# A change to a kernel

A Trainium2 kernel in raw Bass. Each change is traced through the code before it is run; then its result is given, and at the end why.

## The inputs

The reference program's inputs, by name, type and shape:

~~~text
x: float32 [8, 256, 128]
ctx_1024: float32 [8, 256, 128]
mask_BxSxS2_bf1: bool [8, 256, 256]
L0_attn_mem: float32 [64, 128]
L0_attn_wq: float32 [128, 128]
L0_attn_wk: float32 [128, 128]
L0_attn_wv: float32 [128, 128]
L0_attn_wo: float32 [128, 128]
L0_attn_w1: float32 [512, 128]
L0_attn_b1: float32 [512]
L0_attn_w2: float32 [128, 512]
L0_attn_b2: float32 [128]
L0_attn_lin1: float32 [128, 128]
L0_attn_lin2: float32 [128, 128]
L0_attn_alpha: float32 []
L0_attn_theta: float32 []
L0_xattn_wq: float32 [128, 128]
L0_xattn_bq: float32 [128]
L0_xattn_wk: float32 [128, 128]
L0_xattn_bk: float32 [128]
L0_xattn_wv: float32 [128, 128]
L0_xattn_bv: float32 [128]
L0_xattn_wo: float32 [128, 128]
L0_xattn_bo: float32 [128]
L0_ffn_router_w: float32 [8, 128]
L0_ffn_w1: float32 [8, 128, 512]
L0_ffn_w2: float32 [8, 512, 128]
L1_attn_W_Q: float32 [128, 128]
L1_attn_W_K: float32 [128, 128]
L1_attn_W_V: float32 [128, 128]
L1_xattn_igate_w: float32 [8, 384]
L1_xattn_igate_b: float32 [8]
L1_xattn_fgate_w: float32 [8, 384]
L1_xattn_fgate_b: float32 [8]
L1_xattn_out_w: float32 [128]
L1_ffn_gate_w: float32 [8, 128]
L1_ffn_gate_b: float32 [8]
L1_ffn_expert_w: float32 [8, 128, 128]
L1_ffn_expert_b: float32 [8, 128]
~~~

## The kernel

This version passes the check below. Parts that the changes do not touch are left out, as marked.

~~~python
from contextlib import ExitStack
import concourse.bass as bass
from concourse import mybir
F32 = mybir.dt.float32
BF16 = mybir.dt.bfloat16
U8 = mybir.dt.uint8
U32 = mybir.dt.uint32
ALU = mybir.AluOpType
ACT = mybir.ActivationFunctionType
AX = mybir.AxisListType
P = 128
B, S, D = 8, 256, 128
NB = 2
STEPS = B // NB
T = NB * S
NC = T // P
QC = S // P
M = 64
KW = M + S
HID = 512
FC = HID // P
# ... lines 22 to 31 left out
class Signal:
    def __init__(self, sem, per=1, primed=0, extra=0):
        self.sem, self.per, self.primed, self.extra = sem, per, primed, extra
    def count(self, step):
        return self.per + (self.extra if is_first(step) else 0)
    def at(self, step, n=None):
        n = self.count(step) if n is None else n
        return self.sem, self.before(step)[1] + n
    def before(self, step):
        return self.sem, step * self.per + self.primed + (0 if is_first(step) else self.extra)
    def prime(self, eng):
        eng.sem_inc(self.sem, self.primed)
def is_first(step):
    return isinstance(step, int) and step == 0
# ... lines 46 to 66 left out
def decoder_kernel(nc, a, out, parts_dram):
    with ExitStack() as ctx:
        def sb(name, shape, dt=F32, scope=ctx):
            return scope.enter_context(nc.sbuf_tensor(name, shape, dt))
        def signal(name, per=1, primed=0, extra=0):
            return Signal(ctx.enter_context(nc.semaphore(name)), per, primed, extra)
        bank = [ctx.enter_context(nc.psum_tensor(f"bank{i}", [P, 512], F32)) for i in range(8)]
# ... lines 74 to 77 left out
        w1T = sb("w1T", [P, HID])
        w2 = sb("w2", [P, HID])
        w2T = sb("w2T", [P, FC, P])
        w1T_new = sb("w1T_new", [P, HID])
        w2T_new = sb("w2T_new", [P, FC, P])
        b1 = sb("b1", [P, FC])
        b1_new = sb("b1_new", [P, FC])
        b2 = sb("b2", [P, 1])
        b2_new = sb("b2_new", [P, 1])
        rate = sb("rate", [P, 5])
        router = sb("router", [P, E])
        moe_w1 = sb("moe_w1", [P, E, HID])
# ... lines 90 to 94 left out
        gates_w = sb("gates_w", [P, NB, 3, 32 + NB * H2])
# ... lines 96 to 103 left out
        ones = sb("ones", [P, P])
# ... lines 105 to 114 left out
        vT_all = sb("vT_all", [P, STEPS * T])
# ... lines 116 to 120 left out
        zeros_made = signal("zeros_made", 6)
        masks_made = signal("masks_made", 11)
        sums_zero = signal("sums_zero")
        dve_pro = signal("dve_pro", 3)
        xin_loaded = signal("xin_loaded", 16)
        xtok_loaded = signal("xtok_loaded", 16)
        mem_qk = signal("mem_qk")
        mem_q_done = signal("mem_q_done")
        mem_k_done = signal("mem_k_done")
        qk_ready = signal("qk_ready")
        v_ready = signal("v_ready")
        q_copied = signal("q_copied", 1)
        v_copied = signal("v_copied", 6)
        k_copied = signal("k_copied", 2)
        k_copied_too = signal("k_copied_too", 2)
        NU = NB * QC
        scores_a = signal("scores_a", NU, extra=1)
        max_a = signal("max_a", NU, extra=1)
        exp_a = signal("exp_a", NU, extra=1)
        norm_a = signal("norm_a", NU, extra=1)
        pT_a = signal("pT_a", NU, extra=1)
        pTa_copied = signal("pTa_copied", NU, extra=1)
        pTb_copied = signal("pTb_copied", NU, extra=1)
        pv_a = signal("pv_a", NU, extra=1)
        oT_copied = signal("oT_copied", 1, extra=1)
        swa_ready = signal("swa_ready", 1, extra=1)
        vT_copied = signal("vT_copied", 1, extra=1)
        zT_a = signal("zT_a", FC, extra=1)
        z_copied = signal("z_copied", FC)
        hT_a = signal("hT_a", FC, extra=FC)
        pred_a = signal("pred_a", 1)
        e_ready = signal("e_ready", 1)
        eT_tr = signal("eT_tr", 1)
        etok_copied = signal("etok_copied", 1, extra=1)
        zd_ready = signal("zd_ready", NC, extra=1)
# ... lines 156 to 162 stand in the diff
        upd_pe = signal("upd_pe")
        upd_dve = signal("upd_dve")
        updated = signal("updated")
        SR = 2 * DH1 * len(TERMS)
        q_stack = sb("q_stack", [SR, H1 // 2, T], BF16)
        k_stack = sb("k_stack", [SR, H1 // 2, 2, T], BF16)
        v_aug = sb("v_aug", [P, NC, H1, 32])
        neg_max = sb("neg_max", [96, 2, S], BF16)
        seen = sb("seen", [P, E])
        kpad2 = sb("kpad2", [P, H2, T])
        v2_aug = sb("v2_aug", [P, NC, H2, 32])
        ones16 = sb("ones16", [NB * H2, S])
        neg_pm = sb("neg_pm", [96, S], BF16)
        fb_parts = sb("fb_parts", [96, E * P], BF16)
        b_x_loaded = signal("b_x_loaded", 32)
        ctxT_loaded = signal("ctxT_loaded", 16)
        ctx_tok_loaded = signal("ctx_tok_loaded", 16)
        kpad2_loaded = signal("kpad2_loaded", 16 * H2)
        masks_loaded = signal("masks_loaded", 32)
        x_in_used = signal("x_in_used")
        zT_b = signal("zT_b", FC)
        hT_b = signal("hT_b", FC)
        out_mem = signal("out_mem")
        memT_ready = signal("memT_ready")
        lin1 = signal("lin1")
        lin_ready = signal("lin_ready")
        g_ready = signal("g_ready", 2)
        merged = signal("merged")
        merged_tr = signal("merged_tr")
        var_h = signal("var_h")
        rstd_h = signal("rstd_h")
        x_norm_h = signal("x_norm_h", NC)
        x_tr_h = signal("x_tr_h")
        xt_h = signal("xt_h")
        LN = 5
# ... lines 198 to 264 left out
        DEEP = 3
        eu_ready = signal("eu_ready", MU)
        decay_ready = signal("decay_ready", MU)
        c_ready = signal("c_ready", MU)
        pv2_ready = signal("pv2_ready", NB * 2)
        o5_copied = signal("o5_copied", NB)
        o5_tr = signal("o5_tr", NB)
        var2_ready = signal("var2_ready")
        rstd2_ready = signal("rstd2_ready")
        pooled_ready = signal("pooled_ready")
        rep_ready = signal("rep_ready")
        fl_ready = signal("fl_ready")
        fmax_ready = signal("fmax_ready")
        fe_ready = signal("fe_ready")
        f_units = [(2 * cc + c, half) for cc in range(NC // 2) for half in range(2) for c in range(2)]
        FU = len(f_units)
        f_ready = signal("f_ready", FU)
        f_act = signal("f_act", FU, primed=1)
        f_added = signal("f_added", FU // 2)
        out_saved = signal("out_saved", 16, primed=32)
        fb_ready = signal("fb_ready")
        r_zero = signal("r_zero")
        dve_last = signal("dve_last", 4)
        dve_b = signal("dve_b", 119)
        dve_h = signal("dve_h", 5)
        pool_b = signal("pool_b", 2)
        scope_a = ExitStack()
        xin = sb("xin", [P, NB, KW], scope=scope_a)
        xtok = sb("xtok", [P, NC + 1, P], scope=scope_a)
        qT_mem = sb("qT_mem", [P, M], scope=scope_a)
        kpad = sb("kpad", [P, H0, NB, KW], scope=scope_a)
        stats = sb("stats", [P, 2, 16], scope=scope_a)
        oT = sb("oT", [P, T + M], scope=scope_a)
        vT_mem = sb("vT_mem", [P, M], scope=scope_a)
        eT = sb("eT", [P, T + M], scope=scope_a)
# ... lines 300 to 307 stand in the diff
        b1_parts = sb("b1_parts", [96, HID], BF16, scope=scope_a)
        stage = ExitStack()
        qT = sb("qT", [P, T], scope=stage)
        vtok = sb("vtok", [P, NB, 3, P], scope=stage)
        probs = sb("probs", [P, 2, H0, KB], scope=stage)
        probsT_a = sb("probsT_a", [P, 2, H0 * P], scope=stage)
        probsT_b = sb("probsT_b", [WIN, 2, H0 * P], scope=stage)
        stage.close()
        stage = ExitStack()
        th = sb("th", [P, 2, HID], scope=stage)
        ht = sb("ht", [P, 2, HID], scope=stage)
        sl = sb("sl", [P, 2, HID], scope=stage)
        dz = sb("dz", [P, 2, HID], scope=stage)
        stage.close()
        scope_a.close()
        scope_b = ExitStack()
        x_in = sb("x_in", [P, NC, P], scope=scope_b)
        xT_in = sb("xT_in", [P, T], scope=scope_b)
        X = sb("X", [P, NC, P], scope=scope_b)
        XT = sb("XT", [P, T], scope=scope_b)
        Y = sb("Y", [P, NC, P], scope=scope_b)
        R = sb("R", [P, NC, P], scope=scope_b)
        bn = sb("bn", [P, NC, 6], scope=scope_b)
        mv = sb("mv", [P, NC, 2], scope=scope_b)
        deviation = sb("deviation", [P, NC], scope=scope_b)
        rstd = sb("rstd", [P, NC], scope=scope_b)
        ctxT = sb("ctxT", [P, T], scope=scope_b)
        ctx_tok = sb("ctx_tok", [P, NC, P], scope=scope_b)
        mask_q = sb("mask_q", [P, NC, S], U8, scope=scope_b)
        mask_k = sb("mask_k", [P, NC, S], U8, scope=scope_b)
        add_q = sb("add_q", [P, NC, S], scope=scope_b)
        add_k = sb("add_k", [P, NC, S], BF16, scope=scope_b)
        q_parts = sb("q_parts", [P, 3, T], BF16, scope=scope_b)
        k_parts = sb("k_parts", [P, 3, T], BF16, scope=scope_b)
        rec = sb("rec", [P, QC, H1], scope=scope_b)
# ... lines 343 to 380 left out
        stage = ExitStack()
        aq = sb("aq", [P, T], scope=stage)
        ak = sb("ak", [P, T], scope=stage)
        av = sb("av", [P, NC, P], scope=stage)
        ap = sb("ap", [P, NB, 3, P], scope=stage)
        apT = sb("apT", [P, NB, 3 * P], scope=stage)
        ast = sb("ast", [P, 4, NC], scope=stage)
        stage.close()
        stage = ExitStack()
        gi, gf, gl, cs, ga, pm, gm = (hT[0:NB * H2, k, half * S:(half + 1) * S] for k in range(FC) for half in range(2) if (k, half) != (FC - 1, 1))
        pb2 = sb("pb2", [NB * H2, S], BF16, scope=stage)
        a_col = sb("a_col", [P, NC, H2], scope=stage)
        em_col = sb("em_col", [P, NC, H2], scope=stage)
        decay = sb("decay", [P, DEEP, S + P], scope=stage)
        cT = sb("cT", [P, 2, 4, S + P], scope=stage)
        o5 = add_q[:].rearrange("p (b g) s -> p b g s", b=NB)
        den = sb("den", [P, NC, H2], scope=stage)
        hh = o_tok[:].rearrange("p c (h d) -> p c h d", d=DH2)
        hm = sb("hm", [P, 2, NC * H2], scope=stage)
        hrs = sb("hrs", [P, NC * H2], scope=stage)
        gl_act = cT[:].rearrange("p g j s -> p (g j s)")[:, 0:2048].rearrange("p (n f) -> p n f", n=4)
        stage.close()
        stage = ExitStack()
        fb_row = sb("fb_row", [1, 1, E * P], scope=stage)
        fb_m = sb("fb_m", [1, E * P], BF16, scope=stage)
        stage.close()
        scope_b.close()
        block = ctx.enter_context(nc.Block())
        units = [(b, c) for b in range(NB) for c in range(QC)] + [(0, None)]
        def chunks(i):
            return NC + (1 if is_first(i) else 0)
        def s_banks(u):
            return (bank[5], bank[6]) if u % 2 == 0 else (bank[0], bank[2])
        v_banks = (bank[4], bank[7])
        def down_bank(e, c):
# ... lines 416 to 422 stand in the diff
            return ((bank[4], bank[6]), (bank[5], bank[7]), (bank[0], bank[1]))[n % DEEP]
        def k_bank(n):
            return bank[6 + n % 2] if n < 20 else bank[4 + n % 4]
        first_w = [(w[n][:], a[n]) for n in square[:3]] + [
            (xin[:, 0, 0:M], a["L0_attn_memT"]),
            (xin[:, 1, 0:M], a["L0_attn_memT"]),
        ]
        loads_w = [(w[n][:], a[n]) for n in square[3:]] + [
            (w1T[:], a["L0_attn_w1T"]), (w2[:], a["L0_attn_w2"]),
            (w2T[:], a["L0_attn_w2T"].rearrange("(k p) d -> p k d", p=P)),
            (b1[:], a["L0_attn_b1_cols"]),
            (b2[:], a["L0_attn_b2"].unsqueeze(1)),
            (b1_row[:], a["L0_attn_b1"].unsqueeze(0)),
            (rate[:, 0:1], a["L0_attn_alpha"].partition_broadcast(P)),
            (rate[:, 1:2], a["L0_attn_theta"].partition_broadcast(P)),
            (xtok[0:M, NC, :], a["L0_attn_mem"]),
        ]
        late_w = [
            (router[:], a["L0_ffn_router_wT"]),
            (moe_w1[:], a["L0_ffn_w1"].rearrange("e d f -> d e f")),
            (moe_w2[:], a["L0_ffn_w2"].rearrange("e (k p) d -> p e k d", p=P)),
            (x_bq[:], a["L0_xattn_bq"].unsqueeze(1)), (x_bk[:], a["L0_xattn_bk"].unsqueeze(1)),
            (x_bv_rows[:], a["L0_xattn_bv"].partition_broadcast(P)),
            (x_bo_rows[:], a["L0_xattn_bo"].partition_broadcast(P)),
            (out_w_rows[:], a["L1_xattn_out_w"].partition_broadcast(P)),
            (ffn_gw[:], a["L1_ffn_gate_wT"]),
            (ffn_gb_rows[:], a["L1_ffn_gate_b"].partition_broadcast(P)),
            (ffn_w[:], a["L1_ffn_expert_wT"]),
            (ffn_b[:], a["L1_ffn_expert_b"].rearrange("e o -> (e o)").unsqueeze(0)),
        ]
        for row, gate_name in ((0, "igate"), (32, "fgate")):
            for b in range(NB):
                r = slice(row + H2 * b, row + H2 * (b + 1))
                late_w.append((gates_b[r, :], a[f"L1_xattn_{gate_name}_b"].unsqueeze(1)))
                late_w.append((gates_w[:, b, :, r], a[f"L1_xattn_{gate_name}_wT"].rearrange("(j p) e -> p j e", p=P)))
# ... lines 458 to 461 left out
        def _(sp):
# ... lines 463 to 473 left out
            sp.wait_ge(*sums_zero.at(0))
            for dst, src in late_w:
                sp.dma_start(dst, src).then_inc(late_loaded.sem, 16)
            with sp.Fori(0, STEPS - 1) as i:
                sp.wait_ge(*zd_ready.before(i + 1))
                load_xin(i + 1)
                sp.wait_ge(*grads_ready.before(i + 1))
# ... lines 481 to 539 left out
            with sp.Fori(0, STEPS - 1) as i:
                during(i, True)
            during(STEPS - 1, False)
            sp.wait_ge(*out_saved.before(STEPS))
        @block.gpsimd
        def _(pool):
            def select(made, tile, op, fill, base, pattern, channel):
                made.link(pool.affine_select(out=tile, in_=tile, compare_op=op, fill=fill, base=base,
                                             pattern=pattern, channel_multiplier=channel))
            made = Chain(pool, zeros_made, 0)
            made.link(pool.memset(kpad[:], 0.0))
            pool.memset(ident[:], 0.0)
            pool.memset(window[:], 0.0)
            made.link(pool.memset(mem_mask[:], 0.0))
            select(made, ident[:], ALU.not_equal, 1.0, 0, [[-1, P]], 1)
            select(made, mem_mask[:], ALU.is_ge, NEG, 0, [[-1, M]], 1)
            select(made, window[:], ALU.is_gt, NEG, 0, [[1, KB]], -1)
            select(made, window[:], ALU.is_ge, NEG, WIN, [[-1, KB]], 1)
            made.close()
            pool.memset(ones[:], 1.0).then_inc(const_ready.sem, 1)
            pool.memset(future_b[:], 0.0)
            pool.memset(past_b[:], 0.0)
            pool.memset(before_b[:], 1.0)
            pool.memset(head_sel[:], 0.0)
            pool.memset(row_sel[:], 0.0)
            pool.memset(eps[:], EPS)
            pool.iota(iota_e[:], pattern=[[1, E]], base=0, channel_multiplier=0, allow_small_or_imprecise_dtypes=True)
            for t in (b1_parts, q_stack, k_stack, neg_max, neg_pm, kpad2, v_aug, v2_aug, seen, fb_parts):
                pool.memset(t[:], 0.0)
            pool.memset(ones16[:], 1.0)
            made = Chain(pool, masks_made, 0)
            made.link(pool.memset(ones_b[:], 1.0))
            pool.memset(v_aug[:, :, :, DH1:DH1 + 1], 1.0)
            pool.memset(v2_aug[:, :, :, DH2:DH2 + 1], float(DH2) ** -0.5)
            select(made, future_b[:], ALU.is_ge, NEG, 0, [[-1, P]], 1)
            select(made, past_b[:], ALU.is_ge, NEG, 0, [[1, P]], -1)
            select(made, before_b[:], ALU.is_gt, 0.0, 0, [[1, P]], -1)
            for part in range(3):
                rows = slice(32 * part, 32 * part + H1)
                select(made, head_sel[rows], ALU.not_equal, 1.0, 0, [[-1, H1], [0, P]], 1)
# ... lines 580 to 601 stand in the diff
            def k_and_masks(i):
                pool.wait_ge(*kh_ready.at(i))
                pool_chain = Chain(pool, pool_b, i)
                pool_chain.link(pool.tensor_tensor(kr[:], kf[:], k_parts[:, 0, :], ALU.subtract), passed)
                pool_chain.link(pool.tensor_copy(k_parts[:, 1, :], kr[:]))
                pool.tensor_tensor(k_parts[:, 2, :], kr[:], k_parts[:, 1, :], ALU.subtract).then_inc(k_parts_ready.sem, 1)
                wait_apart(pool, passed, *masks_loaded.at(i))
                pool.tensor_scalar(add_q[:], mask_q[:], -1.0, -NEG, ALU.add, ALU.mult)
                pool.tensor_scalar(add_k[:], mask_k[:], -1.0, -NEG, ALU.add, ALU.mult).then_inc(masks_ready.sem, 1)
                pool_chain.close()
            def step(i, following):
                pool.wait_ge(*x_norm.at(i, 2 * NC))
                pool.tensor_tensor(R[:], X[:], X[:], ALU.add).then_inc(x_twice.sem, 1)
                wait_apart(pool, passed, *ctx_tok_loaded.at(i))
                pool.tensor_scalar(v2_aug[:, :, :, 0:DH2], ctx_tok[:].rearrange("p c (h d) -> p c h d", h=H2), float(DH2) ** -0.5, None, ALU.mult).then_inc(v2_ready.sem, 1)
                if following:
                    residual(i + 1)
                    wait_apart(pool, passed, *o5_tr.at(i))
                    k_and_masks(i + 1)
            k_and_masks(0)
            residual(0)
            with pool.Fori(0, STEPS - 1) as i:
                step(i, True)
            step(STEPS - 1, False)
        @block.tensor
        def _(pe):
            pe.wait_ge(first_loaded.sem, 16 * len(first_w))
            pe.matmul(bank[1][:, 0:M], w["L0_attn_wqT"][:], xin[:, 0, 0:M], start=True, stop=True)
            pe.matmul(bank[1][:, M:2 * M], w["L0_attn_wkT"][:], xin[:, 0, 0:M], start=True, stop=True).then_inc(mem_qk.sem, 1)
            pe.wait_ge(*mem_q_done.at(0))
            pe.wait_ge(*mem_k_done.at(0))
            pe.wait_ge(*const_ready.at(0))
            def swa_and_gradients(i):
                nu, last_c = chunks(i), chunks(i) - 1
                pe.wait_ge(*xin_loaded.at(i))
# ... lines 637 to 656 left out
                            last = pe.matmul(dst[:, col:col + KB], qT[:, b * S + c * P:b * S + (c + 1) * P],
                                             kpad[:, h, b, c * P:c * P + KB], start=True, stop=True)
                    last.then_inc(scores_a.sem, 1)
                def transposes(u):
                    b, c = units[u]
                    if u == 0:
                        pe.wait_ge(*v_copied.at(i))
                    else:
                        pe.wait_ge(*pTa_copied.at(i, u))
                        pe.wait_ge(*pTb_copied.at(i, u))
                    wait_apart(pe, passed, *norm_a.at(i, u + 1))
                    s = u % 2
                    for h in range(H0):
                        if c is None:
                            last = pe.transpose(bank[3][0:M, h * P:h * P + M], probs[0:M, s, h, 0:M], ident[0:M, 0:M])
                        else:
                            pe.transpose(bank[3][:, h * P:(h + 1) * P], probs[:, s, h, 0:P], ident[:])
                            last = pe.transpose(bank[4][0:WIN, h * P:(h + 1) * P], probs[:, s, h, P:KB], ident[:])
                    last.then_inc(pT_a.sem, 1)
                def outputs(u):
                    b, c = units[u]
                    s = u % 2
                    pe.wait_ge(*pTb_copied.at(i, u + 1))
                    wait_apart(pe, passed, *pTa_copied.at(i, u + 1))
                    if c is None:
                        pe.wait_ge(*z_copied.at(i))
                    for h in range(H0):
                        r = slice(DH0 * h, DH0 * h + DH0)
                        if c is None:
                            last = pe.matmul(bank[1][r, 0:M], vtok[0:M, 0, 0, r], probsT_a[0:M, s, h * P:h * P + M], start=True, stop=True)
                        else:
                            dst = bank[7][r, (b * QC + c) * P:(b * QC + c + 1) * P]
                            pe.matmul(dst, vtok[:, b, c, r], probsT_a[:, s, h * P:(h + 1) * P], start=True, stop=False)
                            last = pe.matmul(dst, vtok[0:WIN, b, c + 1, r], probsT_b[:, s, h * P:(h + 1) * P], start=False, stop=True)
                    last.then_inc(pv_a.sem, 1)
# ... lines 692 to 698 stand in the diff
                        scores(u + 2)
                    transposes(u)
                    outputs(u)
                    if u == 0:
                        pe.wait_ge(load_w.sem, 16 * len(loads_w))
                    elif u < FC:
                        pe.wait_ge(*z_copied.at(i, u))
                    if u < FC:
                        pe.matmul(bank[1][:], w1T[:, u * P:(u + 1) * P], xin[:, :, M:KW], start=True, stop=True).then_inc(zT_a.sem, 1)
                pe.wait_ge(*max_a.at(i))
                pe.wait_ge(*oT_copied.at(i))
                pe.matmul(bank[0][:], w["L0_attn_woT"][:], oT[:, 0:T], start=True, stop=True).then_inc(swa_ready.sem, 1)
                if is_first(i):
                    pe.matmul(bank[2][:, 0:M], w["L0_attn_woT"][:], oT[:, T:T + M], start=True, stop=True).then_inc(swa_ready.sem, 1)
                    for k in range(FC):
                        last = pe.matmul(bank[1][:, M * (k + 1):M * (k + 2)], w1T[:, k * P:(k + 1) * P], xin[:, 0, 0:M], start=True, stop=True)
                    last.then_inc(zT_a.sem, 1)
                pe.wait_ge(*hT_a.at(i))
                for k in range(FC):
                    last = pe.matmul(bank[3][:], w2T[:, k, :], hT[:, k, 0:T], start=(k == 0), stop=(k == FC - 1))
                if is_first(i):
                    for k in range(FC):
                        last = pe.matmul(bank[4][:, 0:M], w2T[:, k, :], hT[:, k, T:T + M], start=(k == 0), stop=(k == FC - 1))
                last.then_inc(pred_a.sem, 1)
                pe.wait_ge(*e_ready.at(i))
                for c in range(NC):
                    last = pe.transpose(bank[7][:, c * P:(c + 1) * P], eT[:, c * P:(c + 1) * P], ident[:])
                if is_first(i):
                    last = pe.transpose(bank[1][0:M, 0:P], eT[:, T:T + M], ident[:])
                last.then_inc(eT_tr.sem, 1)
                pe.wait_ge(*vT_copied.at(i))
                pe.wait_ge(*etok_copied.at(i))
                def z_and_dh(c):
                    n = P if c < NC else M
# ... lines 733 to 738 stand in the diff
                    pe.matmul(db[0:n], eT[:, c * P:c * P + n], w2[:], start=True, stop=True).then_inc(zd_ready.sem, 1)
                pe.wait_ge(*b1_split.at(0))
                for c in range(3):
                    z_and_dh(c)
                pe.wait_ge(*xtok_loaded.at(i))
                for c in range(last_c + 1):
# ... lines 745 to 750 stand in the diff
            swa_and_gradients(0)
# ... lines 752 to 761 stand in the diff
            pe.wait_ge(*updated.at(0))
            pe.wait_ge(late_loaded.sem, 16 * len(late_w))
            def head(i, n):
                if n == 0:
                    pe.wait_ge(*b_x_loaded.at(i))
                    for k in range(2):
                        pe.matmul(bank[k][:], w1T_new[:, k * P:(k + 1) * P], xT_in[:], start=True, stop=True).then_inc(zT_b.sem, 1)
                if n == 1:
                    for k in range(2, 4):
                        pe.wait_ge(*hT_b.at(i, k - 1))
                        pe.matmul(bank[k - 2][:], w1T_new[:, k * P:(k + 1) * P], xT_in[:], start=True, stop=True).then_inc(zT_b.sem, 1)
                if n == 2:
                    pe.wait_ge(*hT_b.at(i, 3))
                    pe.matmul(bank[0][:], w["L0_attn_lin1T"][:], vT_all[:, bass.ds(i * T, T)], start=True, stop=True).then_inc(lin1.sem, 1)
                    pe.wait_ge(*hT_b.at(i))
                    for k in range(FC):
                        last = pe.matmul(bank[1][:], w2T_new[:, k, :], hT[:, k, 0:T], start=(k == 0), stop=(k == FC - 1))
                    last.then_inc(out_mem.sem, 1)
                if n == 3:
                    pe.wait_ge(*g_ready.at(i, 1))
                    pe.wait_ge(*memT_ready.at(i))
                    pe.matmul(bank[0][:], w["L0_attn_lin2T"][:], memT[:], start=True, stop=True).then_inc(lin_ready.sem, 1)
                if n == 4:
                    pe.wait_ge(*merged.at(i))
                    for c in range(NC):
                        last = pe.transpose(bank[1][:, c * P:(c + 1) * P], g1[:, c * P:(c + 1) * P], ident[:])
                    last.then_inc(merged_tr.sem, 1)
                if n == 5:
                    for c in range(NC):
                        pe.wait_ge(*x_norm_h.at(i, c + 1))
                        last = pe.transpose(bank[0][:, c * P:(c + 1) * P], X1[:, c, :], ident[:])
                    last.then_inc(x_tr_h.sem, 1)
                if n == 6:
                    pe.wait_ge(*xt_h.at(i))
# ... lines 796 to 802 left out
            def step(i, following):
# ... lines 804 to 811 left out
                pe.wait_ge(*f_act.before(i))
# ... lines 813 to 832 left out
                def scores_k(n):
# ... lines 834 to 838 left out
                    elif n < 20:
# ... lines 840 to 976 left out
                def gate_products(j):
                    for b in range(NB):
                        if j == 0:
                            wait_XT(3, b)
                        last = pe.matmul(bank[0][0:32 + NB * H2, 0:S], gates_w[:, b, j, :], (XT if j == 0 else ctxT)[:, b * S:(b + 1) * S],
# ... lines 982 to 1045 left out
                for b in range(NB):
                    for c in range(QC):
                        last = pe.matmul(bank[0][:, b * P:(b + 1) * P], X[:, b * QC + c, :], ones[:], start=(c == 0), stop=(c == QC - 1))
# ... lines 1049 to 1070 left out
            with pe.Fori(0, STEPS - 1) as i:
                step(i, True)
            step(STEPS - 1, False)
        @block.scalar
        def _(act):
# ... lines 1076 to 1078 left out
            def swa_and_gradients(i):
                nu = chunks(i)
# ... lines 1081 to 1099 left out
                for u, (b, c) in enumerate(units[:nu]):
# ... lines 1101 to 1109 left out
                    if u < FC:
                        act.wait_ge(*zT_a.at(i, u + 1))
                        act.activation(hT[:, u, 0:T], bank[1][:], ACT.Identity, bias=b1[:, u:u + 1]).then_inc(z_copied.sem, 1)
                act.wait_ge(*pv_a.at(i))
                act.copy(oT[:, 0:T], bank[7][:]).then_inc(oT_copied.sem, 1)
                if is_first(i):
# ... lines 1116 to 1119 left out
                if is_first(i):
                    act.wait_ge(*zT_a.at(i))
                for k in range(FC if is_first(i) else 0):
                    act.activation(hT[:, k, T:T + M], bank[1][:, M * (k + 1):M * (k + 2)], ACT.Silu, bias=b1[:, k:k + 1]).then_inc(hT_a.sem, 1)
                if is_first(i):
# ... lines 1125 to 1127 left out
                act.copy(etok[:, 0:NC, :], bank[7][:].rearrange("p (c d) -> p c d", c=NC)).then_inc(etok_copied.sem, 1)
                if is_first(i):
                    act.copy(etok[0:M, NC, :], bank[1][0:M, 0:P]).then_inc(etok_copied.sem, 1)
                for c in range(chunks(i)):
                    n, s = (P if c < NC else M), c % 2
                    act.wait_ge(*zd_ready.at(i, c + 1))
                    if c >= 2:
                        act.wait_ge(*dz_ready.at(i, c - 1))
                        act.wait_ge(*grads_ready.at(i, c - 1))
                    act.activation(th[0:n, s], zd_banks(c)[0][0:n], ACT.Tanh, scale=0.5)
                    act.activation(ht[0:n, s], zd_banks(c)[0][0:n], ACT.Silu).then_inc(sg_ready.sem, 1)
            swa_and_gradients(0)
            with act.Fori(0, STEPS - 1) as i:
# ... lines 1141 to 1146 left out
            def head(i, n):
                if n in (0, 1):
                    for k in range(2 * n, 2 * n + 2):
                        act.wait_ge(*zT_b.at(i, k + 1))
                        act.activation(hT[:, k, 0:T], bank[k % 2][:], ACT.Silu, bias=b1_new[:, k:k + 1]).then_inc(hT_b.sem, 1)
# ... lines 1152 to 1236 left out
                    act.wait_ge(*eu_ready.at(i, n + 1))
                    if n >= DEEP:
                        act.wait_ge(*c_ready.at(i, n - DEEP + 1))
                    eb = m_banks(n)[0]
                    act.activation(decay[:, n % DEEP, 0:S], eb[:, 0:S], ACT.Exp, bias=a_col[:, b * QC, h:h + 1])
                    act.activation(decay[:, n % DEEP, S:S + P], eb[:, S:S + P], ACT.Exp, bias=a_col[:, b * QC + 1, h:h + 1]).then_inc(decay_ready.sem, 1)
                    if n == 10:
                        copy_mixed(0)
                copy_mixed(1)
                if following:
                    act.wait_ge(*q_parts_ready.at(i + 1))
                    keys(i + 1)
                act.wait_ge(*var2_ready.at(i))
                act.activation(hrs[:], hm[:, 0, :], ACT.Sqrt, bias=eps[:, 0:1], scale=1.0 / DH2).then_inc(rstd2_ready.sem, 1)
                x_copy(4)
                act.wait_ge(*pooled_ready.at(i))
                act.activation(pooled_rep[:], bank[0][:, 0:NB * P].rearrange("p (b q) -> p b q", b=NB), ACT.Copy, scale=1.0 / S).then_inc(rep_ready.sem, 1)
                act.wait_ge(*fmax_ready.at(i))
                act.activation(fe[:], fl[:], ACT.Exp).then_inc(fe_ready.sem, 1)
                for n in range(FU):
                    act.wait_ge(*f_ready.at(i, n + 1))
                    if n >= 4:
                        act.wait_ge(*f_added.at(i, n // 2 - 1))
                    act.activation(gl_act[:, n % 4], bank[4 + n % 4][:], ACT.Gelu).then_inc(f_act.sem, 1)
            for n in range(HEAD_PARTS):
                if n == 2:
                    act.wait_ge(*k_parts_ready.at(0))
                head(0, n)
                if n == 0:
                    keys(0)
            act.wait_ge(*fb_ready.at(0))
            with act.Fori(0, STEPS - 1) as i:
                step(i, True)
            step(STEPS - 1, False)
# ... lines 1271 to 1277 stand in the diff
            dve.wait_ge(*mem_q_done.at(0))
            for h in range(H0):
                r = slice(DH0 * h, DH0 * h + DH0)
                for b in range(NB):
                    last = dve.tensor_copy(kpad[r, h, b, 0:M], bank[1][r, M:2 * M])
            last.then_inc(mem_k_done.sem, 1)
            dve.wait_ge(*const_ready.at(0))
            def swa_and_gradients(i):
                nu = chunks(i)
                chain = Chain(dve, dve_a, i)
                dve.wait_ge(*qk_ready.at(i))
                for h in range(2):
                    r = slice(DH0 * h, DH0 * h + DH0)
                    dve.tensor_copy(kpad[r, h, :, M:KW], bank[6][r].rearrange("p (b t) -> p b t", b=NB)).then_inc(k_copied.sem, 1)
                def maxima(u):
                    b, c = units[u]
                    n, keys, s = (M, M, u % 2) if c is None else (P, KB, u % 2)
                    if u >= 2:
                        dve.wait_ge(*pT_a.at(i, u - 1))
                    wait_apart(dve, passed, *scores_a.at(i, u + 1))
                    mask = mem_mask if c is None else window
                    for h in range(H0):
                        src = s_banks(u)[h // 2][0:n, (h % 2) * KB:(h % 2) * KB + keys]
                        last = dve.tensor_tensor_reduce(probs[0:n, s, h, 0:keys], src, mask[0:n, 0:keys], 1.0, NEG,
                                                        ALU.add, ALU.max, stats[0:n, s, h:h + 1])
                    chain.link(last)
                    dve.tensor_scalar(stats[0:n, s, 4:8], stats[0:n, s, 0:4], -float(DH0) ** -0.5, None, ALU.mult).then_inc(max_a.sem, 1)
                def normalise(u):
                    n, keys, s = (M, M, u % 2) if units[u][1] is None else (P, KB, u % 2)
                    dve.wait_ge(*exp_a.at(i, u + 1))
                    chain.link(dve.reciprocal(stats[0:n, s, 12:16], stats[0:n, s, 8:12]))
                    dve.tensor_tensor(probs[0:n, s, :, 0:keys], probs[0:n, s, :, 0:keys],
                                      stats[0:n, s, 12:16].unsqueeze(2).to_broadcast([n, H0, keys]), ALU.mult).then_inc(norm_a.sem, 1)
                maxima(0)
                maxima(1)
                normalise(0)
                for u, (b, c) in enumerate(units[:nu]):
                    s = u % 2
                    dve.wait_ge(*pT_a.at(i, u + 1))
                    if c is None:
                        dve.memset(probsT_b[:, s, 0:1], 0.0).then_inc(pTb_copied.sem, 1)
                    else:
                        dve.tensor_copy(probsT_b[:, s], bank[4][0:WIN]).then_inc(pTb_copied.sem, 1)
                    if u + 2 < nu:
                        maxima(u + 2)
                    if u + 1 < nu:
                        normalise(u + 1)
                dve.wait_ge(*swa_ready.at(i, 1))
                dve.tensor_copy(vT_all[:, bass.ds(i * T, T)], bank[0][:]).then_inc(vT_copied.sem, 1)
                dve.wait_ge(*vT_copied.at(i))
                dve.wait_ge(*pred_a.at(i))
                last = dve.scalar_tensor_tensor(eT[:, 0:T], bank[3][:], b2[:, 0:1], vT_all[:, bass.ds(i * T, T)], ALU.add, ALU.subtract)
                if is_first(i):
                    chain.link(dve.scalar_tensor_tensor(eT[:, T:T + M], bank[4][:, 0:M], b2[:, 0:1], vT_mem[:], ALU.add, ALU.subtract))
                    last = dve.tensor_scalar(eT[:, T:T + M], eT[:, T:T + M], float(B), None, ALU.mult)
                last.then_inc(e_ready.sem, 1)
                if is_first(i):
                    dve.wait_ge(load_w.sem, 16 * len(loads_w))
                    dve.wait_ge(*masks_made.at(0))
                    chain.link(dve.tensor_copy(b1_parts[0:1, :], b1_row[:]))
                    chain.link(dve.tensor_tensor(b1_rest[:], b1_row[:], b1_parts[0:1, :], ALU.subtract))
                    chain.link(dve.tensor_copy(b1_mid[:], b1_rest[:]))
                    dve.tensor_copy(b1_parts[32:33, :], b1_mid[:])
                    dve.tensor_tensor(b1_parts[64:65, :], b1_rest[:], b1_mid[:], ALU.subtract).then_inc(b1_split.sem, 1)
                for c in range(chunks(i)):
                    n, s = (P if c < NC else M), c % 2
# ... lines 1344 to 1354 stand in the diff
            swa_and_gradients(0)
            with dve.Fori(0, STEPS - 1) as i:
                swa_and_gradients(i + 1)
            dve.tensor_scalar(rate[:, 2:3], rate[:, 0:1], -1.0, 1.0, ALU.mult, ALU.add)
            dve.tensor_scalar(rate[:, 3:4], rate[:, 1:2], -1.0, None, ALU.mult)
            dve.tensor_scalar(rate[:, 4:5], rate[:, 1:2], -0.5, None, ALU.mult).then_inc(upd_dve.sem, 1)
            dve.wait_ge(upd_dve.sem, 1)
# ... lines 1362 to 1368 stand in the diff
            dve.wait_ge(upd_dve.sem, 2)
            for new, old, grad, step_of in pairs:
                last = dve.scalar_tensor_tensor(new, grad, rate[:, step_of:step_of + 1], new, ALU.mult, ALU.add)
            last.then_inc(updated.sem, 1)
            dve.wait_ge(late_loaded.sem, 16 * len(late_w))
            pro = Chain(dve, dve_pro, 0)
            pro.link(dve.tensor_copy(fb_parts[0:1, :], ffn_b[:]))
            pro.link(dve.tensor_tensor(fb_row[:, 0], ffn_b[:], fb_parts[0:1, :], ALU.subtract))
            pro.link(dve.tensor_copy(fb_m[:], fb_row[:, 0]))
            dve.tensor_copy(fb_parts[32:33, :], fb_m[:])
            dve.tensor_tensor(fb_parts[64:65, :], fb_row[:, 0], fb_m[:], ALU.subtract).then_inc(fb_ready.sem, 1)
            def statistics(chain, x=R, st=bn, m=mv, ready=var_ready, parts=NB, done=None):
                part = [range(p * NC // parts, (p + 1) * NC // parts) for p in range(parts)]
                marks = []
                for p in range(parts):
                    if done:
                        dve.wait_ge(*done[p])
                    for c in part[p]:
                        last = dve.bn_stats(st[:, c, :], x[:, c, :])
                    marks.append(chain.mark(last))
                for p in range(parts):
                    wait_apart(dve, passed, *chain.links.at(chain.step, marks[p]))
                    for c in part[p]:
                        last = dve.bn_aggr(m[:, c, :], st[:, c, :])
                    last.then_inc(ready.sem, 1)
            def normalised(chain, i, n, dst):
                for b in range(NB):
                    dve.wait_ge(*rstd_ready.at(i, n * NB + b + 1))
                    cc = slice(b * QC, (b + 1) * QC)
                    chain.link(dve.reciprocal(rstd[:, cc], deviation[:, cc]))
                    for c in range(b * QC, (b + 1) * QC):
                        dve.tensor_scalar(dst[:, c, :], R[:, c, :], mv[:, c, 0:1], rstd[:, c:c + 1], ALU.subtract, ALU.mult).then_inc(x_norm.sem, 1)
            dve.memset(R[:], 0.0).then_inc(r_zero.sem, 1)
            dve.wait_ge(*r_zero.at(0))
            def head(i, n, chain):
                if n == 2:
# ... lines 1405 to 1407 left out
                    dve.tensor_scalar(memT[:], bank[1][:], b2_new[:, 0:1], None, ALU.add).then_inc(memT_ready.sem, 1)
# ... lines 1409 to 1649 left out
            with dve.Fori(0, STEPS - 1) as i:
                step(i, True)
            step(STEPS - 1, False)
            chain = Chain(dve, dve_last, 0)
            dve.wait_ge(out_saved.sem, 16 * STEPS + 16)
            statistics(chain)
            normalised(chain, STEPS, 0, Y)
# ... lines 1657 to 1690 left out
~~~

## The check

Each version is built for the chip and then run in the instruction-level simulator with its race detector on. The run must end, and the outputs must be finite and agree with the reference within bounds. A version can fail by a data race, a semaphore race, a deadlock, NaN or inf, wrong values, a read of memory that it has not written, or a refusal by the build. The simulator fills memory that was never written with NaN and refuses most reads of bytes that still belong to an earlier tile.

## Change 1, to the kernel above

~~~diff
--- before.py
+++ after.py
@@ -156,7 +156,6 @@
         b1_split = signal("b1_split")
         sg_ready = signal("sg_ready", NC, extra=1)
         dz_ready = signal("dz_ready", NC, extra=1)
-        bias_summed = signal("bias_summed", NC, extra=1)
         grads_ready = signal("grads_ready", NC, extra=1)
         grads_added = signal("grads_added", 1)
         dve_a = signal("dve_a", 2 * NU + 2 * NC, extra=2 + 1 + 2 + 3)
@@ -300,8 +299,7 @@
         etok = sb("etok", [P, NC + 1, P], scope=scope_a)
         grad1 = sb("grad1", [P, HID], scope=scope_a)
         grad2 = sb("grad2", [P, HID], scope=scope_a)
-        dz_sum = sb("dz_sum", [P, HID], scope=scope_a)
-        e_sum = sb("e_sum", [P, P], scope=scope_a)
+        grad_b = sb("grad_b", [P, FC + 1], scope=scope_a)
         b1_row = sb("b1_row", [1, HID], scope=scope_a)
         b1_rest = sb("b1_rest", [1, HID], scope=scope_a)
         b1_mid = sb("b1_mid", [1, HID], BF16, scope=scope_a)
@@ -416,7 +414,7 @@
             return bank[0] if e == E - 1 and c >= QC else bank[2 + e % 2]
         HEAD_PARTS = 7
         def zd_banks(c):
-            return ((bank[5], bank[6]), (bank[4], bank[2]), (bank[7], bank[1]))[c % 3]
+            return (bank[5], bank[4])[c % 2], (bank[6], bank[2], bank[7])[c % 3]
         def q_bank(n):
             return bank[4 + n % 4] if n < 12 else (bank[4], bank[5], bank[2])[n % 3]
         def m_banks(n):
@@ -580,22 +578,6 @@
                 select(made, row_sel[32 * part:32 * part + 1], ALU.not_equal, 1.0, 0, [[0, P]], 1)
             made.link(pool.tensor_copy(ident_b[:], ident[:]))
             made.close()
-            pool.wait_ge(*sums_zero.at(0))
-            def sums(i):
-                for c in range(chunks(i)):
-                    n, s = (P if c < NC else M), c % 2
-                    pool.wait_ge(*dz_ready.at(i, c + 1))
-                    if c == 0:
-                        pool.wait_ge(*etok_copied.at(i))
-                    if c > 0:
-                        pool.wait_ge(*bias_summed.at(i, c))
-                    elif not is_first(i):
-                        pool.wait_ge(*bias_summed.before(i))
-                    pool.tensor_tensor(e_sum[0:n], e_sum[0:n], etok[0:n, c, :], ALU.add)
-                    pool.tensor_tensor(dz_sum[0:n], dz_sum[0:n], dz[0:n, s], ALU.add).then_inc(bias_summed.sem, 1)
-            sums(0)
-            with pool.Fori(0, STEPS - 1) as i:
-                sums(i + 1)
             def residual(i):
                 pool.wait_ge(*x_norm_h.at(i))
                 pool.tensor_tensor(R1[:], X1, x_bo_rows[:].unsqueeze(1).to_broadcast([P, NC, P]), ALU.add).then_inc(x_plus.sem, 1)
@@ -692,7 +674,6 @@
                 scores(0)
                 if not is_first(i):
                     pe.wait_ge(*grads_added.before(i))
-                    pe.wait_ge(*bias_summed.before(i))
                 scores(1)
                 for u in range(nu):
                     if u + 2 < nu:
@@ -733,6 +714,8 @@
                     zb, db = zd_banks(c)
                     if c >= 3:
                         pe.wait_ge(*dz_ready.at(i, c - 2))
+                    elif c == 2:
+                        pe.wait_ge(*sg_ready.at(i, 1))
                     x_c = xin[:, c // QC, M + (c % QC) * P:M + (c % QC + 1) * P] if c < NC else xin[:, 0, 0:M]
                     pe.matmul(zb[0:n], x_c, w1T[:], start=True, stop=False)
                     pe.matmul(zb[0:n], row_sel[:, 0:n], b1_parts[:], start=False, stop=True)
@@ -745,6 +728,10 @@
                     n, s = (P if c < NC else M), c % 2
                     pe.wait_ge(*dz_ready.at(i, c + 1))
                     pe.matmul(bank[0][:], xtok[0:n, c, :], dz[0:n, s], start=(c == 0), stop=(c == last_c))
+                    for k in range(FC):
+                        pe.matmul(bank[1][:, k:k + 1], dz[0:n, s, k * P:(k + 1) * P], ones[0:n, 0:1],
+                                  start=(c == 0 and k == 0), stop=(c == last_c), skip_group_check=True)
+                    pe.matmul(bank[1][:, FC:FC + 1], etok[0:n, c, :], ones[0:n, 0:1], start=False, stop=(c == last_c), skip_group_check=True)
                     pe.matmul(bank[3][:], etok[0:n, c, :], ht[0:n, s], start=(c == 0), stop=(c == last_c)).then_inc(grads_ready.sem, 1)
                     if c + 3 <= last_c:
                         z_and_dh(c + 3)
@@ -752,10 +739,6 @@
             with pe.Fori(0, STEPS - 1) as i:
                 swa_and_gradients(i + 1)
             pe.wait_ge(*grads_added.before(STEPS))
-            pe.wait_ge(*bias_summed.before(STEPS))
-            for k in range(FC):
-                pe.matmul(bank[1][:, k:k + 1], dz_sum[:, k * P:(k + 1) * P], ones[:, 0:1], start=True, stop=True)
-            pe.matmul(bank[1][:, FC:FC + 1], e_sum[:], ones[:, 0:1], start=True, stop=True)
             for k in range(FC):
                 last = pe.transpose(bank[4][:, k * P:(k + 1) * P], grad2[:, k * P:(k + 1) * P], ident[:])
             last.then_inc(upd_pe.sem, 1)
@@ -1271,7 +1254,7 @@
             roots(STEPS, 0)
         @block.vector
         def _(dve):
-            for t in (gates_w, dz_sum, e_sum, grad1, grad2):
+            for t in (gates_w, grad_b, grad1, grad2):
                 last = dve.memset(t[:], 0.0)
             last.then_inc(sums_zero.sem, 1)
             dve.wait_ge(*zeros_made.at(0, 1))
@@ -1344,11 +1327,11 @@
                     dve.wait_ge(*sg_ready.at(i, c + 1))
                     if c >= 2:
                         dve.wait_ge(*grads_ready.at(i, c - 1))
-                        dve.wait_ge(*bias_summed.at(i, c - 1))
                     chain.link(dve.scalar_tensor_tensor(sl[0:n, s], ht[0:n, s], -1.0, th[0:n, s], ALU.add, ALU.mult))
                     chain.link(dve.tensor_tensor(sl[0:n, s], ht[0:n, s], sl[0:n, s], ALU.subtract))
                     dve.scalar_tensor_tensor(dz[0:n, s], sl[0:n, s], 1.0, zd_banks(c)[1][0:n], ALU.add, ALU.mult).then_inc(dz_ready.sem, 1)
                 dve.wait_ge(*grads_ready.at(i))
+                dve.tensor_tensor(grad_b[:], grad_b[:], bank[1][:, 0:FC + 1], ALU.add)
                 dve.tensor_tensor(grad1[:], grad1[:], bank[0][:], ALU.add)
                 dve.tensor_tensor(grad2[:], grad2[:], bank[3][:], ALU.add).then_inc(grads_added.sem, 1)
                 chain.close()
@@ -1362,7 +1345,7 @@
             dve.wait_ge(*upd_pe.at(0))
             pairs = [(w1T_new[:], w1T[:], grad1[:], 4),
                      (w2T_new[:].rearrange("p k d -> p (k d)"), w2T[:].rearrange("p k d -> p (k d)"), bank[4][:], 3),
-                     (b1_new[:], b1[:], bank[1][:, 0:FC], 4), (b2_new[:], b2[:], bank[1][:, FC:FC + 1], 3)]
+                     (b1_new[:], b1[:], grad_b[:, 0:FC], 4), (b2_new[:], b2[:], grad_b[:, FC:FC + 1], 3)]
             for new, old, grad, step_of in pairs:
                 last = dve.tensor_scalar(new, old, rate[:, 2:3], None, ALU.mult)
             last.then_inc(upd_dve.sem, 1)
~~~

### Trace

1. Diff, in order.
   - The signal `bias_summed` goes.
   - SBUF `dz_sum` [P,512] and `e_sum` [P,128] go, and `grad_b` [P,5] F32 comes.
   - `zd_banks(c)`: z was 5,4,7 and dh was 6,2,1, both by c%3. Now z is 5,4 by c%2 and dh is 6,2,7 by c%3.
   - The pool function `sums` goes, with its waits on `sums_zero`, `dz_ready`, `etok_copied` and `bias_summed`.
   - PE drops one wait before `scores(1)`.
   - `z_and_dh` gains `elif c == 2: pe.wait_ge(*sg_ready.at(i, 1))`.
   - The grads loop gains five one-column matmuls per chunk into bank 1, columns 0..4.
   - The PE tail loses its bias matmuls. DVE memsets `grad_b` instead of the two sums.
   - DVE drops a wait per chunk, adds bank 1 into `grad_b`, and `pairs` reads `grad_b`.

2. Bank 1 accumulation. Chunk 0, k=0 has `start=True`. The Trainium skill's PSUM page says this clears the bits of the whole 2 KiB bank on the quadrants written. The output is 128 partitions, so all four quadrants clear. Columns 1..4 follow with `start=False`, find clear bits and overwrite. Chunks 1..3 accumulate in all five columns, and no later start falls in the bank. In the first step chunk 4 has n=64, which shortens only the contraction, so the outputs still cover 128 partitions. The sums come out right. Operands: dz[0:n, s, 128 columns] and ones[0:n, 0:1] are F32 SBUF starting at partition 0, with PSUM output, which is legal.

3. Who else holds bank 1? In the first step `pe.transpose(bank[1][0:M, 0:P], ...)` is read by ACT into `etok[0:M, NC, :]`. PE waits `etok_copied.at(i)`, which at step 0 is 2 and covers that copy. In the next step the first printed writer of bank 1 is the u=0 `w1T` matmul, after `grads_added.before(i)`. The `grad_b` add precedes the incrementing `grad2` add on the in-order DVE queue, so its read is ordered ahead in the same manner as `grad1`'s read of bank 0. Bank 1 closes.

4. `grad_b` is zeroed by DVE before use, and successive adds to it are separated by the whole step's other DVE work and waits. The final read in `pairs` comes after `upd_pe`, which PE raises after `grads_added.before(STEPS)`; that count includes the last add. The shapes match: [P,4] with `b1`, [P,1] with `b2`. `ones` is filled by pool with a `const_ready` increment, and PE waits on that before its steps.

5. Removed waits. Does any `dz` slot lose its guard? For c>=2 DVE still waits `grads_ready.at(i, c - 1)`. That increment is on the bank 3 matmul, issued after every matmul reading dz of chunk c-2, and the skill says matmuls complete in program order. `etok` is rewritten by ACT in the next step after PE's later transposes, so its PE readers are finished. Pool now reaches `k_and_masks(0)` early, but it is held by `kh_ready.at(0)` there. SBUF use falls by about 2.5 KiB per partition, so no sum is needed.

6. dh banks. Chunks 0,1,2,3,4 use 6,2,7,6,2. Chunk 2 in bank 7: its former content, the eT transposes, was read by ACT before `etok_copied`, which is waited. Chunk 3 in bank 6 needs chunk 0's dz; `dz_ready.at(i, c - 2)` with c=3 is n=1, which is chunk 0. Chunk 4 in bank 2 needs chunk 1's dz; n=2 gives it. These hold.

7. z banks. Chunks 0,1,2,3,4 use 5,4,5,4,5. The readers are the ACT Tanh and Silu, with `sg_ready` raised on Silu. Chunk 2 overwrites chunk 0 in bank 5, and the new wait `sg_ready.at(i, 1)` covers both ACT reads of chunk 0. That one is closed.

8. Does chunk 3's z write wait for ACT's reads of chunk 1 in bank 4? PE runs z_and_dh(0), (1), (2), then at c=0 waits `dz_ready.at(i, 1)`, does the chunk 0 grads, and calls z_and_dh(3). There c>=3 takes the first branch, `dz_ready.at(i, 1)`, so the `elif` is not reached. dz of chunk 0 on DVE needs only `sg_ready.at(i, 1)`. ACT's chunk 1 raises `sg_ready` to base+2, and nothing PE has waited on includes it: `sg_ready` was waited to base+1 and `dz_ready` to base+1. `xtok_loaded` concerns a DMA issued for this step's input; its issuing lines are left out, but nothing printed ties it to chunk 1's Silu. So PE's `zb` matmul for chunk 3 into bank 4 and ACT's Tanh/Silu out of bank 4 for chunk 1 are unordered. Under the old mapping chunk 3 reused bank 5 of chunk 0, for which `dz_ready` 1 was exact.

9. First step, chunk 4: z bank 5 was chunk 2's. PE has waited `dz_ready.at(0, 2)`, which implies `sg_ready` 2, not 3. ACT's chunk 2 waits `dz_ready` 1 and `grads_ready` 1, so its Tanh may run while PE writes chunk 4. The same gap appears a second time.

10. Would timing hide it? After sg 1, ACT needs two 512-column activations for chunk 1, while DVE needs three chained 512-column operations before dz 1, and PE then runs the grads. The overlap may not happen in a given run, so the numbers may come out right. No semaphore orders the pair, however, and a detector working from orderings reports it. The skill's PSUM page says a TensorE write against a ScalarE access in one bank and quadrant is a collision.

11. Deadlock check: `sg_ready.at(i, 1)` needs only `zd_ready` 1, raised by chunk 0's dh matmul, already issued. ACT's c=2 wait on `grads_ready` 1 needs PE past z_and_dh(2), which needs only sg 1. No cycle appears.

12. Weighing: accumulation, bias sums, slot reuse and liveness hold. The two-bank z rotation kept a wait made for three banks, and it is uncovered at chunk 3 in every step. The forecast is an unordered PSUM access on bank 4 between PE and ACT, met in the first step.

Verdict before the run: it fails with a data race (chance of passing: 8 in 100).

### Result

The version failed with a data race.

~~~text
PsumBankConflict: PSUM bank conflict (core 0): PE WRITE(bank4) and the earlier Activation READ(bank4) both use PSUM bank 4, partitions 0-31, and nothing orders them: the earlier instruction is Activation instruction #56 and engine PE is only synchronized with Activation instructions through #54.
Prior Instruction I-3194 : ACT Activation out=[dt.float32@ht_set+512:[[1024, 128], [1, 512]]] in=[dt.float32@bank4_set:[[512, 128], [1, 512]], 0, 1, 0] func=ActivationFunctionType.Silu  update:S[sg_ready]++1
Current Instruction I-662 :  PE Matmult wait:S[dz_ready]>=1 out=[dt.float32@bank4_set:[[512, 128], [1, 512]]] in=[dt.float32@w1T_set:[[512, 128], [1, 512]], dt.float32@xin_set+512:[[640, 128], [1, 128]]] start_tensor_calc=True stop_tensor_calc=False tile_size=(128, 128) tile_position=(0, 0) 
~~~

## Trying a fix

Step 8 found this: PE's chunk 3 z write of bank 4 carries only `dz_ready` >= 1, while the earlier Silu into `ht_set+512` is chunk 1's, Activation #56; PE is synchronized through #54. Step 9 has chunk 4's equal gap.

~~~diff
--- before.py
+++ after.py
@@ -715,6 +715,6 @@
                     if c >= 3:
                         pe.wait_ge(*dz_ready.at(i, c - 2))
-                    elif c == 2:
-                        pe.wait_ge(*sg_ready.at(i, 1))
+                    if c >= 2:
+                        pe.wait_ge(*sg_ready.at(i, c - 1))
                     x_c = xin[:, c // QC, M + (c % QC) * P:M + (c % QC + 1) * P] if c < NC else xin[:, 0, 0:M]
                     pe.matmul(zb[0:n], x_c, w1T[:], start=True, stop=False)
~~~

Each reuse of a z bank now waits for the Silu of chunk c - 2: counts 1, 2 and, in the first step, 3. The dh guard stays. Chunk 3 needs `zd_ready` 2 and chunk 4 needs `dz_ready` 1 and `grads_ready` 1, all issued earlier, so no cycle forms. The remaining risk is bank 1, which DVE now reads at a step's end, against the left-out matmuls that open the next step; they likely use other banks. Chance of passing: 88 in 100.

The patched version passed the check.

The patched version passed; it was not run on a chip. The patch cures the fault at chunk 3, and at chunk 4 by the code, though no run tested that count alone. The added waits hold a z write, and what follows it in PE's queue, until ACT has read the same bank. The forecast's "they likely use other banks" guessed at left-out matmuls; the pass shows no conflict there but does not name their banks.

## Why change 1 failed

The rule comes from the message and the Trainium skill's PSUM page: accesses by two engines to one bank and quadrant must be ordered, or on a chip they can collide, with an error and wrong data. Before the change the three-bank rotation gave each z write from chunk 3 on a bank whose last reads, by ACT, were already implied by the `dz_ready` count. A chip would be exposed whenever the two overlap; whether its timing brings them together was not run.

The trace in hindsight. The forecast was right, and by the true cause. Step 8 decided it.

Step 1 misstates a count: "DVE drops a wait per chunk". The removed wait stood under `if c >= 2`, so it is two waits in an ordinary step of four chunks and three in the first step of five.

Step 9's second gap, chunk 4 over chunk 2 in bank 5, is real by the code but was not reached by the failing run. The patched version lacks it, since PE there waits for `sg_ready` 3. Step 10's doubt about timing is settled for the checker only. The passing run supports the conclusions of steps 2 to 6 and 11.

To carry over. When a rotation of PSUM banks is shortened for one operand, recompute for every trip which chunk last used the bank and whether the wait counts that chunk's readers. A wait that was exact for three banks falls one chunk short for two.
